# A change to a kernel

A Trainium2 kernel in raw Bass. Each change is traced through the code before it is run; then its result is given, and at the end why.

## The inputs

From the reference program:

~~~python
kernel_name = 'mk_vit_tower_cls_d1_tok_img768_r4_23d01a'
~~~

The reference program's inputs, by name, type and shape:

~~~text
x: float32 [64, 3, 112, 112]
cls_tok: float32 [1, 1, 192]
L0_tok_W: float32 [3840, 192]
L0_tok_b: float32 [192]
L0_tok_gamma: float32 [192]
L0_tok_beta: float32 [192]
L0_attn_Wq: float32 [192, 96]
L0_attn_Wk: float32 [192, 96]
L0_attn_Wv: float32 [192, 192]
L0_attn_Wgk1: float32 [192, 16]
L0_attn_Wgk2: float32 [16, 96]
L0_attn_bgk2: float32 [96]
L0_attn_Wg: float32 [192, 192]
L0_attn_o_norm_w: float32 [16]
L0_attn_Wo: float32 [192, 192]
L0_ffn_f_know: float32 [128, 192, 128]
L0_ffn_r_know: float32 [128, 128, 192]
L0_ffn_W_fk: float32 [192, 64]
L0_ffn_b_fk: float32 [64]
L0_ffn_W_rk: float32 [192, 64]
L0_ffn_b_rk: float32 [64]
L0_ffn_emb_fk: float32 [128, 64]
L0_ffn_emb_rk: float32 [128, 64]
~~~

## The kernel

This version passes the check below. Parts that the changes do not touch are left out, as marked.

~~~python
from contextlib import ExitStack
import numpy as np
import concourse.bass as bass
from concourse import mybir
from concourse.alu_op_type import AluOpType as ALU
ACT = mybir.ActivationFunctionType
F32, BF16 = mybir.dt.float32, mybir.dt.bfloat16
I32, U32, U16 = mybir.dt.int32, mybir.dt.uint32, mybir.dt.uint16
AX = mybir.AxisListType
B, C, HW, PATCH = 64, 3, 112, 16
GRID = HW // PATCH
NPATCH = GRID * GRID
T = NPATCH + 1
D, KD, H = 192, 96, 12
HK, HV = KD // H, D // H
LR = 16
DH = D // 2
PAIRS = B // 2
ROWS = 2 * T
PROWS = 2 * NPATCH
WIN = PATCH + 2
HALF = WIN // 2
KC = C * WIN
XW = HW + 2
EPS = 1e-5
GATE_DIV = 16.0
CLAMP = 43.0 * GATE_DIV
NTOK = B * T
NTILE = NTOK // 128
NN, R, DS, TOPK = 128, 128, 64, 4
GQ = 4
MAXT = (NTOK * TOPK + NN * 127) // 128
NG = -(-MAXT // GQ)
NG += NG % 2
SLOTS = NG * GQ * 128
SH = ((1, 1), (2, 2), (2, 0), (0, 2), (0, 0))
def vit_kernel(nc, x, cls_tok, tok_W, tok_b, tok_gamma, tok_beta, Wq, Wk, Wv, Wgk1, Wgk2, bgk2, Wg,
               o_norm_w, Wo, f_know, r_know, W_fk, b_fk, W_rk, b_rk, emb_fk, emb_rk, out):
    h1_d = nc.dram_tensor("h1_d", [NTOK, D], F32, kind="Internal").ap()
    xs_d = nc.dram_tensor("xs_d", [SLOTS, D], F32, kind="Internal").ap()
    hp_d = nc.dram_tensor("hp_d", [SLOTS, R], F32, kind="Internal").ap()
    hs_d = nc.dram_tensor("hs_d", [SLOTS, R], F32, kind="Internal").ap()
    op_d = nc.dram_tensor("op_d", [SLOTS, D], F32, kind="Internal").ap()
    out_d = out.rearrange("b t d -> (b t) d")
    with ExitStack() as top:
        def sbt(name, shape, dt=F32):
            return top.enter_context(nc.sbuf_tensor(name, shape, dt))
# ... lines 48 to 50 left out
        psum = [top.enter_context(nc.psum_tensor(f"bank{i}", [128, 512], F32)) for i in range(8)]
        sems = {}
        def S(name):
            if name not in sems:
                sems[name] = top.enter_context(nc.semaphore(name))
            return sems[name]
        def hold(eng, name, value, who):
            eng.wait_ge(S(name), value)
            eng.sem_inc(S(f"passed_{who}"), 1)
        K = dict(nc=nc, S=S, hold=hold, know=know, ident=ident, mhalf=mhalf, psum=psum, h1_d=h1_d, xs_d=xs_d,
# ... lines 61 to 64 left out
NCHUNK = (PAIRS - 2) // 2
KCH = 6
NMASK = 9
TAIL = NCHUNK * KCH
def part1(K, x, cls_tok, tok_W, tok_b, tok_gamma, tok_beta, Wq, Wk, Wv, Wgk1, Wgk2, bgk2, Wg, o_norm_w, Wo,
# ... lines 70 to 72 left out
    with ExitStack() as ctx:
        def sb(name, shape, dt=F32):
            return ctx.enter_context(nc.sbuf_tensor(name, shape, dt))
        S, hold = K["S"], K["hold"]
# ... lines 77 to 80 left out
        weff = sb("weff", [2 * KC, HALF, D])
        raw = sb("raw", [KC, 2, GRID, XW])
        img = sb("img", [2 * KC, 2, 2, GRID, HW])
        wq = sb("wq", [DH, 2, KD]); wk = sb("wk", [DH, 2, KD])
        wgk = sb("wgk", [DH, 2, KD]); wgk1T = sb("wgk1T", [LR, 2, DH])
        wgk1 = sb("wgk1", [DH, 2, LR]); wgk2 = sb("wgk2", [LR, KD])
        wv = sb("wv", [DH, 2, D]); wg = sb("wg", [DH, 2, D]); wo = sb("wo", [DH, 2, D])
        onw = sb("onw", [DH, 1]); bgk = sb("bgk", [KD, 1])
        tokb = sb("tokb", [128, D]); gam = sb("gam", [128, D]); bet = sb("bet", [128, D])
        causal = sb("causal", [128, T])
        headm = sb("headm", [KD, H])
        carry = sb("carry", [KD, 2, T])
        s0 = sb("s0", [128, D]); st6 = sb("st6", [128, 2, 6]); mv = sb("mv", [128, 2, 2])
        rs0 = sb("rs0", [128, 1]); rs1 = sb("rs1", [128, 1]); ve = sb("ve", [128, 2])
        xn0 = sb("xn0", [128, D]); xg = sb("xg", [128, D]); xn = sb("xn", [ROWS, D])
        hnT = sb("hnT", [DH, 2, 128])
        zz = sb("zz", [KD, ROWS]); mz = sb("mz", [KD, ROWS]); az = sb("az", [KD, ROWS]); ez = sb("ez", [KD, ROWS])
        lz = sb("lz", [KD, ROWS]); gl = sb("gl", [KD, 2, T]); gs = sb("gs", [KD, 2, T])
        dd = sb("dd", [KD, 2, T]); dc = sb("dc", [KD, 2, T]); eq = sb("eq", [KD, ROWS]); ek = sb("ek", [KD, ROWS])
        qt = sb("qt", [KD, 2, T]); kt = sb("kt", [KD, 2, 2, 64]); qx = sb("qx", [KD, 2, 2, H, T])
        vv = sb("vv", [128, 2, H, 2, HV]); att = sb("att", [128, 2, H, T])
        sq = sb("sq", [T, H * 2 * HV]); ms = sb("ms", [T, H * 2]); mse = sb("mse", [T, H * 2]); rso = sb("rso", [T, H * 2])
        on = sb("on", [T, 2, D]); eg = sb("eg", [DH, 2 * ROWS]); eg1 = sb("eg1", [DH, 2 * ROWS])
        sg = sb("sg", [DH, 2 * ROWS]); gate = sb("gate", [DH, 2, 2, ROWS]); oT = sb("oT", [DH, 2, 2, ROWS])
        ps_tok, ps_T, ps_qkg, ps_vg, ps_sa, ps_sb, ps_o, ps_wo = psum
        block = ctx.enter_context(nc.Block())
        N, DEPTH = PAIRS, 3
        T0 = 6
        def ticks(eng, body):
            for t in range(T0):
                body(t, t % 2, lambda d, t=t: 0 <= t - d < N, t)
            with eng.Fori(0, (N - T0) // 2) as j:
                for u in range(2):
                    body(T0 + u + 2 * j, u, lambda d: True, T0)
            for t in range(N, N + DEPTH):
                body(t, t % 2, lambda d, t=t: 0 <= t - d < N, t)
        @block.sync
        def _(eng):
# ... lines 119 to 132 left out
            def load_pair(i, u, first):
                if not first or i:
                    hold(eng, "img", i * 32, "sp")
                for b in range(2):
                    src = xr[:, :, bass.ds(i * 2 + b, 1), :, :]
                    for c in range(C):
                        p = c * WIN
                        eng.dma_start(raw[p + 1:p + 17, b, :, 1:1 + HW], src[c, :, 0]).then_inc(S("rows"), 16)
                    eng.dma_start(raw[0:KC:WIN, b, 1:GRID, 1:1 + HW],
                                  src[:, PATCH - 1, 0, 0:GRID - 1, :]).then_inc(S("rows"), 16)
                    eng.dma_start(raw[WIN - 1:KC:WIN, b, 0:GRID - 1, 1:1 + HW],
                                  src[:, 0, 0, 1:GRID, :]).then_inc(S("rows"), 16)
                hold(eng, "rows", i * 160 + 160, "sp")
                if not first:
# ... lines 147 to 154 left out
            eng.wait_ge(S("weff_done"), 1)
            eng.wait_ge(S("cst"), 9)
            pads = []
            for dst in (xs_d, hs_d):
# ... lines 159 to 161 left out
            def clear(flat, at, n, m):
                eng.dma_start(flat[:, bass.ds(at, n * m)].rearrange("p (n m) -> p n m", n=n),
                              zeros[:, 0:m].unsqueeze(1).to_broadcast([128, n, m])).then_inc(S("zeroed"), 16)
            with eng.Fori(0, NCHUNK) as j:
                for u in range(2):
# ... lines 167 to 178 left out
            for b in range(2):
                eng.dma_start(h1v[b, 1:T], h_res[b * NPATCH:(b + 1) * NPATCH, :, :]).then_inc(S("h1_out"), 16)
                eng.dma_start(h1v[b, 0:1], h_res[PROWS + b:PROWS + b + 1, :, :]).then_inc(S("h1_out"), 16)
            eng.wait_ge(S("h1_out"), 64)
            eng.wait_ge(S("know_in"), 32 * NCHUNK)
            eng.wait_ge(S("zeroed"), 32 * NCHUNK + 32)
        @block.gpsimd
        def _(eng):
            eng.memset(know[:, 0:5 * HALF * D], 0.0).then_inc(S("cleared"), 1)
            eng.memset(raw[:, :, :, :], 0.0).then_inc(S("img_clear"), 1)
            eng.memset(img[:, :, :, :, :], 0.0).then_inc(S("img_clear"), 1)
            eng.memset(zeros[:, :], 0.0).then_inc(S("cst"), 1)
            eng.memset(mhalf[:, :], -0.5).then_inc(S("cst"), 1)
            eng.memset(ident[:, :], 0.0).then_inc(S("cst"), 1)
            eng.memset(causal[:, :], 0.0).then_inc(S("cst"), 1)
            eng.memset(headm[:, :], 1.0).then_inc(S("cst"), 1)
            eng.memset(carry[:, :, :], 1.0).then_inc(S("cst"), 1)
            eng.memset(kt[:, :, :, :], 0.0).then_inc(S("cst"), 1)
            eng.memset(vv[:, :, :, :, :], 0.0).then_inc(S("cst"), 1)
            eng.memset(hnT[:, :, :], 0.0).then_inc(S("cst"), 1)
            eng.wait_ge(S("cst"), 9)
            done = 0
            def masked(tile, keep, fill, base, step, channel):
                nonlocal done
                if done:
                    eng.wait_ge(S("masks"), done)
                eng.affine_select(out=tile, in_=tile, compare_op=keep, fill=fill, base=base,
                                  pattern=[[step, tile.shape[1]]], channel_multiplier=channel).then_inc(S("masks"), 1)
                done += 1
# ... lines 208 to 215 left out
            eng.memset(carry[:, :, 0:1], 0.0).then_inc(S("masks"), 1)
            eng.memset(carry[:, :, NPATCH:T], 0.0).then_inc(S("masks"), 1)
            eng.wait_ge(S("masks"), NMASK)
            def power(dst, src, n, name):
                eng.tensor_tensor(dst, src, mhalf[0:src.shape[0], 0:n], ALU.pow).then_inc(S(name), 1)
            def tick(t, u, has, first):
                if has(3):
# ... lines 223 to 229 left out
                if has(1):
                    i = t - 1
                    eng.wait_ge(S("qt"), i + 1)
                    if first >= 3:
                        eng.wait_ge(S("scores"), i - 1)
                    for b in range(2):
                        eng.tensor_tensor(qx[:, 1 - u, b, :, :], qt[:, b, :].unsqueeze(1).to_broadcast([KD, H, T]),
                                          headm[:, :].unsqueeze(2).to_broadcast([KD, H, T]),
                                          ALU.mult).then_inc(S("qx"), 1)
            ticks(eng, tick)
        @block.scalar
        def _(eng):
            rowv = lambda v: v.rearrange("(o n) -> o n", o=1)
            for dst, src in ((tokb, tok_b), (gam, tok_gamma), (bet, tok_beta)):
                eng.dma_start(dst[:, :], rowv(src).to_broadcast([128, D])).then_inc(S("ld"), 16)
            eng.dma_start(h_res[PROWS:ROWS, :, :],
                          cls_tok.rearrange("a b d -> a (b d)").unsqueeze(1).to_broadcast([2, PAIRS, D])).then_inc(S("ld"), 16)
            for dst, src in ((wq, Wq), (wk, Wk), (wv, Wv), (wg, Wg), (wo, Wo), (wgk1, Wgk1)):
                eng.dma_start(dst[:, :, :], src.rearrange("(k p) n -> p k n", p=DH)).then_inc(S("ld"), 16)
            eng.dma_start(wgk2[:, :], Wgk2).then_inc(S("ld"), 16)
            eng.dma_start(bgk[:, :], bgk2.rearrange("(p o) -> p o", o=1)).then_inc(S("ld"), 16)
            for h in range(KD // HV):
                eng.dma_start(onw[h * HV:(h + 1) * HV, :], o_norm_w.rearrange("(p o) -> p o", o=1)).then_inc(S("ld"), 16)
            def tick(t, u, has, first):
                if has(1):
                    i = t - 1
                    eng.wait_ge(S("T1"), i + 1)
                    if first >= 2:
                        eng.wait_ge(S("proj"), i)
                    src = ps_T[0:DH, 0:2 * ROWS].rearrange("p (k c) -> p k c", k=2)
                    dst = hnT[:, :, 0:ROWS].rearrange("p k (b t) -> p k b t", b=2)
                    eng.activation(dst[:, :, :, 0:NPATCH], src[:, :, 0:PROWS].rearrange("p k (b t) -> p k b t", b=2),
                                   ACT.Copy).then_inc(S("hnT"), 1)
                    eng.activation(dst[:, :, :, NPATCH], src[:, :, PROWS:ROWS], ACT.Copy).then_inc(S("hnT"), 1)
                if has(3):
                    i = t - 3
                    eng.wait_ge(S("pv"), i + 1)
                    if first >= 4:
                        eng.wait_ge(S("ms"), i)
                    eng.activation(sq[:, :], ps_o[0:T, 0:2 * D], ACT.Square).then_inc(S("sq"), 1)
                if has(1):
                    i = t - 1
                    gk = ps_qkg[0:KD, 2 * ROWS:3 * ROWS]
# ... lines 273 to 285 left out
                    if first >= 2:
                        eng.wait_ge(S("eg1"), i)
                    eng.activation(eg[:, :], ps_vg[0:DH, D:D + 2 * ROWS], ACT.Exp, scale=-1.0).then_inc(S("eg"), 1)
                    if first >= 3:
                        eng.wait_ge(S("pv"), i - 1)
                    for b in range(2):
                        eng.activation(vv[64 * b:64 * b + 64, 1 - u, :, b, :],
                                       ps_vg[64 * b:64 * b + 64, 0:D].rearrange("p (h v) -> p h v", h=H),
                                       ACT.Copy).then_inc(S("vv"), 1)
                    eng.wait_ge(S("dc"), i + 1)
                    if first >= 2:
                        eng.wait_ge(S("qt"), i)
                        eng.wait_ge(S("kt"), i)
                    flat = dc[:, :, :].rearrange("p b t -> p (b t)")
                    eng.activation(ek[:, :], flat, ACT.Exp, scale=-1.0 / GATE_DIV).then_inc(S("ek"), 1)
# ... lines 301 to 303 left out
        def _(eng):
            eng.wait_ge(S("w_in"), 480)
            for n in range(4):
                a = stage[0:2 * KC, 0] if n == 0 else weff[:, :, :]
                if n:
                    eng.wait_ge(S("wsum"), n)
                eng.tensor_tensor(weff[:, :, :], a, stage[0:2 * KC, n + 1], ALU.add).then_inc(S("wsum"), 1)
            eng.wait_ge(S("wsum"), 4)
            eng.wait_ge(S("ld"), 16 * 18)
            eng.wait_ge(S("masks"), NMASK)
            eng.tensor_scalar(wo[:, :, :], wo[:, :, :], onw[:, 0:1], None, ALU.mult).then_inc(S("weff_done"), 1)
            eng.wait_ge(S("w1T"), 1)
            eng.tensor_copy(wgk1T[:, :, :], ps_T[0:LR, 0:D].rearrange("p (k c) -> p k c", k=2)).then_inc(S("w1Tc"), 1)
            eng.wait_ge(S("wgkps"), 1)
            eng.tensor_copy(wgk[:, :, :], ps_T[0:DH, 0:2 * KD].rearrange("p (k c) -> p k c", k=2)).then_inc(S("wgk"), 1)
            def norm_stats(src, rows, l, i):
                eng.bn_stats(st6[0:rows, l, :], src).then_inc(S(f"st{l}"), 1)
                hold(eng, f"st{l}", i + 1, "dve")
                eng.bn_aggr(mv[0:rows, l, :], st6[0:rows, l, :]).then_inc(S(f"mv{l}"), 1)
                eng.wait_ge(S(f"mv{l}"), i + 1)
                eng.tensor_scalar(ve[0:rows, l:l + 1], mv[0:rows, l, 1:2], EPS, None, ALU.add).then_inc(S(f"ve{l}"), 1)
            def tick(t, u, has, first):
                if has(3):
                    i = t - 3
                    eng.wait_ge(S("sq"), i + 1)
                    eng.tensor_reduce(ms[:, :], sq[:, :].rearrange("p (g v) -> p g v", v=HV), AX.X,
                                      ALU.add).then_inc(S("ms"), 1)
                    eng.wait_ge(S("ms"), i + 1)
                    eng.tensor_scalar(mse[:, :], ms[:, :], 1.0 / HV, EPS, ALU.mult, ALU.add).then_inc(S("mse"), 1)
                if has(2):
                    i = t - 2
                    if first >= 4:
                        eng.wait_ge(S("pv"), i - 1)
                    eng.wait_ge(S("scores"), i + 1)
                    for n, bank in enumerate((ps_sa, ps_sb)):
                        eng.tensor_tensor(att[:, u, 6 * n:6 * n + 6, :],
                                          bank[:, 0:300].rearrange("p (h t) -> p h t", h=6),
                                          causal[:, :].unsqueeze(1).to_broadcast([128, 6, T]),
                                          ALU.mult).then_inc(S("att"), 1)
                if has(3):
                    i = t - 3
                    eng.wait_ge(S("rso"), i + 1)
                    if first >= 4:
                        eng.wait_ge(S("T2"), i)
                    eng.tensor_tensor(on[:, :, :].rearrange("p b (h v) -> p h b v", h=H),
                                      ps_o[0:T, 0:2 * D].rearrange("p (h b v) -> p h b v", h=H, b=2),
                                      rso[:, :].rearrange("p (h b) -> p h b", h=H).unsqueeze(3).to_broadcast([T, H, 2, HV]),
                                      ALU.mult).then_inc(S("on"), 1)
                if has(0):
                    i = t
                    eng.wait_ge(S("tok"), i + 1)
                    eng.tensor_tensor(s0[0:PROWS, :], ps_tok[0:PROWS, 0:D], tokb[0:PROWS, :], ALU.add).then_inc(S("s0"), 1)
                    hold(eng, "s0", i + 1, "dve")
                    norm_stats(s0[0:PROWS, :], PROWS, 0, i)
                if has(3):
                    i = t - 3
                    eng.wait_ge(S("T2"), i + 1)
                    if first >= 5:
                        eng.wait_ge(S("wo"), i - 1)
                    src = ps_T[0:DH, 256:256 + 2 * ROWS].rearrange("p (k b t) -> p k b t", k=2, b=2)
                    gv = gate[:, 1 - u, :, :].rearrange("p k (b t) -> p k b t", b=2)
                    dst = oT[:, 1 - u, :, :]
                    eng.tensor_tensor(dst[:, :, 0:PROWS].rearrange("p k (b t) -> p k b t", b=2), src[:, :, :, 0:NPATCH],
                                      gv[:, :, :, 0:NPATCH], ALU.mult).then_inc(S("oT"), 1)
                    eng.tensor_tensor(dst[:, :, PROWS:ROWS], src[:, :, :, NPATCH], gv[:, :, :, NPATCH],
                                      ALU.mult).then_inc(S("oT"), 1)
                if has(0):
                    i = t
                    eng.wait_ge(S("rs0"), i + 1)
                    eng.tensor_scalar(xn0[0:PROWS, :], s0[0:PROWS, :], mv[0:PROWS, 0, 0:1], rs0[0:PROWS, 0:1],
                                      ALU.subtract, ALU.mult).then_inc(S("xn0"), 1)
                    eng.wait_ge(S("xn0"), i + 1)
                    eng.tensor_tensor(xg[0:PROWS, :], xn0[0:PROWS, :], gam[0:PROWS, :], ALU.mult).then_inc(S("xg"), 1)
                    eng.wait_ge(S("xg"), i + 1)
                    eng.tensor_tensor(h_res[0:PROWS, i, :], xg[0:PROWS, :], bet[0:PROWS, :], ALU.add).then_inc(S("h0"), 1)
                    hold(eng, "h0", i + 1, "dve")
                    norm_stats(h_res[0:ROWS, i, :], ROWS, 1, i)
                if has(1):
                    i = t - 1
                    eng.wait_ge(S("zz"), i + 1)
                    eng.tensor_scalar(mz[:, :], zz[:, :], 0.0, None, ALU.min).then_inc(S("mz"), 1)
                    eng.wait_ge(S("mz"), i + 1)
                    eng.wait_ge(S("lz"), i + 1)
                    eng.tensor_tensor(gl[:, :, :].rearrange("p b t -> p (b t)"), mz[:, :], lz[:, :],
                                      ALU.subtract).then_inc(S("gl"), 1)
                    eng.wait_ge(S("gl"), i + 1)
                    eng.tensor_tensor(gl[:, :, 0:1], gl[:, :, 0:1], gl[:, :, NPATCH:T], ALU.add).then_inc(S("gl2"), 1)
                    eng.wait_ge(S("gl2"), i + 1)
                    eng.tensor_tensor_scan(gs[:, :, :].rearrange("p b t -> p (b t)"),
                                           carry[:, :, :].rearrange("p b t -> p (b t)"),
                                           gl[:, :, :].rearrange("p b t -> p (b t)"), 0.0, ALU.mult,
                                           ALU.add).then_inc(S("gs"), 1)
                    eng.wait_ge(S("gs"), i + 1)
                    eng.tensor_tensor(dd[:, :, :], gs[:, :, :], gs[:, :, T // 2 - 1:T // 2].to_broadcast([KD, 2, T]),
                                      ALU.subtract).then_inc(S("dd"), 1)
                    eng.wait_ge(S("dd"), i + 1)
                    if first >= 2:
                        eng.wait_ge(S("eq"), i)
                    eng.tensor_scalar(dc[:, :, :], dd[:, :, :], -CLAMP, CLAMP, ALU.max, ALU.min).then_inc(S("dc"), 1)
                    eng.wait_ge(S("eg"), i + 1)
                    eng.tensor_scalar(eg1[:, :], eg[:, :], 1.0, None, ALU.add).then_inc(S("eg1"), 1)
                if has(0):
                    i = t
                    eng.wait_ge(S("rs1"), i + 1)
                    if first >= 1:
                        eng.wait_ge(S("T1"), i)
                    eng.tensor_scalar(xn[:, :], h_res[0:ROWS, i, :], mv[0:ROWS, 1, 0:1], rs1[0:ROWS, 0:1],
                                      ALU.subtract, ALU.mult).then_inc(S("xn"), 1)
                if has(1):
                    i = t - 1
                    eng.wait_ge(S("eg1"), i + 1)
                    eng.reciprocal(sg[:, :], eg1[:, :]).then_inc(S("sg"), 1)
                    eng.wait_ge(S("ek"), i + 1)
                    if first >= 3:
                        eng.wait_ge(S("scores"), i - 1)
                    eng.tensor_tensor(kt[:, 1 - u, :, 0:T], ps_qkg[0:KD, ROWS:2 * ROWS].rearrange("p (b t) -> p b t", b=2),
                                      ek[:, :].rearrange("p (b t) -> p b t", b=2), ALU.mult).then_inc(S("kt"), 1)
                    eng.wait_ge(S("eq"), i + 1)
                    if first >= 2:
                        eng.wait_ge(S("qx"), 2 * i)
                    eng.scalar_tensor_tensor(out=qt[:, :, :], in0=ps_qkg[0:KD, 0:ROWS].rearrange("p (b t) -> p b t", b=2),
                                             scalar=float(HK) ** -0.5, in1=eq[:, :].rearrange("p (b t) -> p b t", b=2),
                                             op0=ALU.mult, op1=ALU.mult).then_inc(S("qt"), 1)
                    eng.wait_ge(S("sg"), i + 1)
                    eng.wait_ge(S("vv"), 2 * i + 2)
                    eng.tensor_tensor(gate[:, 1 - u, :, :], ps_vg[0:DH, D:D + 2 * ROWS].rearrange("p (k c) -> p k c", k=2),
                                      sg[:, :].rearrange("p (k c) -> p k c", k=2), ALU.mult).then_inc(S("gate"), 1)
                if has(3):
                    i = t - 3
                    eng.wait_ge(S("wo"), i + 1)
                    eng.tensor_tensor(h_res[0:ROWS, i, :], h_res[0:ROWS, i, :], ps_wo[0:ROWS, 0:D],
                                      ALU.add).then_inc(S("h1"), 1)
            ticks(eng, tick)
        @block.tensor
        def _(eng):
# ... lines 439 to 448 left out
            def tick(t, u, has, first):
                if has(1):
                    i = t - 1
                    eng.wait_ge(S("xn"), i + 1)
                    if first >= 2:
                        eng.wait_ge(S("hnT"), 2 * i)
                    for k in range(2):
                        last = eng.transpose(ps_T[0:DH, k * ROWS:(k + 1) * ROWS], xn[:, k * DH:(k + 1) * DH],
                                             ident[0:ROWS, 0:ROWS])
                    last.then_inc(S("T1"), 1)
                if has(3):
                    i = t - 3
                    eng.wait_ge(S("att"), 2 * i + 2)
                    eng.wait_ge(S("vv"), 2 * i + 2)
                    if first >= 4:
                        eng.wait_ge(S("on"), i)
                    for h in range(H):
                        last = eng.matmul(ps_o[0:T, h * 2 * HV:(h + 1) * 2 * HV], att[:, 1 - u, h, :],
                                          vv[:, 1 - u, h, :, :], start=True, stop=True)
                    last.then_inc(S("pv"), 1)
                if has(2):
                    i = t - 2
                    eng.wait_ge(S("qx"), 2 * i + 2)
                    eng.wait_ge(S("kt"), i + 1)
                    if first >= 3:
                        eng.wait_ge(S("att"), 2 * i)
                    for b in range(2):
                        for n, bank in enumerate((ps_sa, ps_sb)):
                            last = eng.matmul(bank[64 * b:64 * b + 64, 0:300], kt[:, u, b, :],
                                              qx[:, u, b, 6 * n:6 * n + 6, :], start=True, stop=True)
                    last.then_inc(S("scores"), 1)
                if has(0):
                    i = t
                    eng.wait_ge(S("img"), 32 * i + 32)
                    if first >= 1:
                        eng.wait_ge(S("s0"), i)
                    for v in range(HALF):
                        lhs = img[:, u, :, :, :].rearrange("p b y w -> p (b y w)")[:, v:v + PATCH * (PROWS - 1) + 1:PATCH]
                        last = eng.matmul(ps_tok[0:PROWS, 0:D], lhs, weff[:, v, :], start=(v == 0), stop=(v == HALF - 1))
                    last.then_inc(S("tok"), 1)
                if has(1):
                    i = t - 1
                    eng.wait_ge(S("hnT"), 2 * i + 2)
                    if first >= 2:
                        eng.wait_ge(S("qt"), i)
                        eng.wait_ge(S("kt"), i)
                    for slot, w in ((2, wgk), (1, wk), (0, wq)):
                        for k in range(2):
                            last = eng.matmul(ps_qkg[0:KD, slot * ROWS:(slot + 1) * ROWS], w[:, k, :], hnT[:, k, 0:ROWS],
                                              start=(k == 0), stop=(k == 1))
                    last.then_inc(S("gkps"), 1)
                    if first >= 2:
                        eng.wait_ge(S("gate"), i)
                        eng.wait_ge(S("vv"), 2 * i)
                    for m in range(2):
                        for k in range(2):
                            eng.matmul(ps_vg[0:DH, D + m * ROWS:D + (m + 1) * ROWS], wg[:, k, m * DH:(m + 1) * DH],
                                       hnT[:, k, 0:ROWS], start=(k == 0), stop=(k == 1))
                    for k in range(2):
                        for b in range(2):
                            last = eng.matmul(ps_vg[64 * b:64 * b + 64, 0:D], hnT[:, k, T * b:T * b + 64],
                                              wv[:, k, :], start=(k == 0), stop=(k == 1))
                    last.then_inc(S("proj"), 1)
                if has(3):
                    i = t - 3
                    hold(eng, "on", i + 1, "pe")
                    if first >= 4:
                        hold(eng, "oT", 2 * i, "pe")
                    for b in range(2):
                        for k in range(2):
                            c = 256 + k * ROWS + b * T
                            last = eng.transpose(ps_T[0:DH, c:c + T], on[:, b, k * DH:(k + 1) * DH], ident[0:T, 0:T])
                    last.then_inc(S("T2"), 1)
                    eng.wait_ge(S("oT"), 2 * i + 2)
                    if first >= 4:
                        eng.wait_ge(S("h1"), i)
                    for k in range(2):
                        last = eng.matmul(ps_wo[0:ROWS, 0:D], oT[:, 1 - u, k, :], wo[:, k, :], start=(k == 0), stop=(k == 1))
                    last.then_inc(S("wo"), 1)
            ticks(eng, tick)
def part2(K, f_know, r_know, W_fk, b_fk, W_rk, b_rk, emb_fk, emb_rk):
    nc, S, hold, know, ident, mhalf, psum = (K[k] for k in ("nc", "S", "hold", "know", "ident", "mhalf", "psum"))
# ... lines 531 to 535 left out
    HT = NT4 // 2
    IDX, EXPS, ZS, REC = 0, 8, 16, 18
    with ExitStack() as ctx:
        def sb(name, shape, dt=F32):
            return ctx.enter_context(nc.sbuf_tensor(name, shape, dt))
# ... lines 541 to 549 left out
        before = sb("before", [128, 128], BF16)
# ... lines 551 to 569 left out
        def ticks(eng, body, depth, n=N, t0=T0):
            for t in range(t0):
                body(t, t % 2, lambda d, t=t: 0 <= t - d < n, t)
            with eng.Fori(0, (n - t0) // 2) as j:
                for u in range(2):
                    body(t0 + u + 2 * j, (t0 + u) % 2, lambda d: True, t0)
            for t in range(n, n + depth):
                body(t, t % 2, lambda d, t=t: 0 <= t - d < n, t)
# ... lines 578 to 587 left out
        def xg_of(r, u):
            return xg[:, u, :, :].rearrange("p q d -> p (q d)")[:, 0:GQ * width_in[r]].rearrange(
                "p (q d) -> p q d", q=GQ)
        def eo_of(r, u):
            return eo[:, u, :, :].rearrange("p q d -> p (q d)")[:, 0:GQ * width_out[r]].rearrange(
                "p (q d) -> p q d", q=GQ)
# ... lines 594 to 600 left out
            def group_rows(dram, g):
                return dram[bass.ds(g * (GQ * 128), GQ * 128), :].rearrange("(q p) d -> p q d", p=128)
# ... lines 603 to 605 left out
                def tick(t, u, has, first, r=r):
                    if has(0):
                        if first >= 2:
                            hold(eng, f"xTp{r}", t - 1, "sp")
                        eng.dma_start(xg_of(r, u), group_rows(sorted_in[r], t)).then_inc(S(f"rows_in{r}{u}"), 16)
                    if has(2):
                        g = t - 2
                        hold(eng, f"eoA{r}", g + 1, "sp")
                        hold(eng, f"eoV{r}", g + 1, "sp")
                        eng.dma_start(group_rows(sorted_out[r], g), eo_of(r, u)).then_inc(S(f"rows_out{r}{u}"), 16)
# ... lines 616 to 622 left out
            def tick(t, u, has, first):
                if has(0):
                    if first >= 2:
                        hold(eng, "y", t - 1, "sp")
                    eng.dma_start(resid[:, u, :], h1_d[bass.ds(t * 128, 128), :]).then_inc(S(f"resid{u}"), 16)
                if has(1):
                    i = t - 1
                    hold(eng, "y", i + 1, "sp")
                    eng.dma_start(out_d[bass.ds(i * 128, 128), :], rows_out[:, 1 - u, :]).then_inc(S(f"out{1 - u}"), 16)
# ... lines 632 to 635 left out
        def _(eng):
# ... lines 637 to 652 left out
            def tick(t, u, has, first):
                if has(0):
                    eng.wait_ge(S("veb"), t + 1)
                    eng.tensor_tensor(rs[:, :], ve[:, :], mhalf[:, 0:1], ALU.pow).then_inc(S("rsb"), 1)
            ticks(eng, tick, 2)
            eng.wait_ge(S("ordered"), 1)
            def scatter(r, u, n_pos, n_rows, row_sem, dram, width):
                hold(eng, f"pos{r}", n_pos, "pool")
                hold(eng, row_sem, n_rows, "pool")
                for j in range(TOPK):
                    eng.indirect_dma_start(
                        out=dram, out_offset=bass.IndirectOffsetOnAxis(ap=posI[:, r, u, j:j + 1], axis=0),
                        in_=rows_out[:, u, 0:width], in_offset=None).then_inc(S(f"scat{r}{u}"), 16)
            def gather(u, dram, width, sem):
                for j in range(TOPK):
                    eng.indirect_dma_start(
                        out=got[:, u, j, 0:width], out_offset=None, in_=dram,
                        in_offset=bass.IndirectOffsetOnAxis(ap=gposI[:, u, j:j + 1], axis=0)).then_inc(S(f"{sem}{u}"), 16)
            def tick(t, u, has, first):
                if has(0):
                    scatter(0, u, t + 1, t + 1, "staged", sorted_in[0], D)
# ... lines 674 to 676 left out
            def tick(t, u, has, first):
                if has(0):
                    hold(eng, "gpos", t + 1, "pool")
                    if first >= 2:
                        hold(eng, "mix", 4 * (t - 1), "pool")
                    gather(u, sorted_out[0], R, "gath")
                if has(1):
                    scatter(1, 1 - u, t, 4 * t, "mix", sorted_in[1], R)
# ... lines 685 to 687 left out
            def tick(t, u, has, first):
                if has(0):
                    hold(eng, "gpos", N + t + 1, "pool")
                    if first >= 2:
                        hold(eng, "y", t - 1, "pool")
                    gather(u, sorted_out[1], D, "gathy")
            ticks(eng, tick, 0)
        @block.scalar
        def _(eng):
# ... lines 697 to 709 left out
            eng.activation(embT[:, :, :], psum[4][:, 0:2 * NN].rearrange("p (r n) -> p r n", r=2),
                           ACT.Copy).then_inc(S("embT"), 1)
            def tick(t, u, has, first):
                if has(2):
                    i = t - 2
                    eng.wait_ge(S("rankp"), i + 1)
                    eng.activation(rank[:, i, :], psum[0][:, 0:2 * NN], ACT.Copy).then_inc(S("rank"), 1)
                if has(1):
                    i = t - 1
# ... lines 719 to 721 left out
                    eng.activation(lg[:, :, :], psum[1][:, 0:2 * NN].rearrange("p (r n) -> p r n", r=2),
                                   ACT.Copy).then_inc(S("lg"), 1)
                if has(0):
                    eng.wait_ge(S("T3"), t + 1)
                    if first >= 1:
                        eng.wait_ge(S("qp"), t)
                    eng.activation(hT2[:, :, :], psum[2][0:DH, 0:256].rearrange("p (k c) -> p k c", k=2),
                                   ACT.Copy).then_inc(S("hT2"), 1)
                    eng.activation(hn2[:, t, :], xn2[:, :], ACT.Copy).then_inc(S("hn2"), 1)
                if has(1):
                    i = t - 1
# ... lines 733 to 749 left out
            def tick(t, u, has, first):
                if has(0):
                    if first >= 2:
                        eng.wait_ge(S(f"scat0{u}"), 64 * (t // 2) if isinstance(t, int) else (t - u) * 32)
                    eng.activation(rows_out[:, u, :], hn2[:, t, :], ACT.Copy).then_inc(S("staged"), 1)
            ticks(eng, tick, 0)
            for r in range(2):
                def tick(t, u, has, first, r=r):
                    if has(0):
# ... lines 759 to 761 left out
                        eng.activation(xT[0:DH if r == 0 else 128, u, 0:512 if r == 0 else 256],
                                       psum[0][0:DH if r == 0 else 128, 0:512 if r == 0 else 256],
                                       ACT.Copy).then_inc(S(f"xTA{r}"), 1)
                    if has(1):
                        g = t - 1
# ... lines 767 to 769 left out
                        eng.activation(eo_of(r, 1 - u)[:, 0:2, :],
                                       psum[2 + 2 * (1 - u)][:, 0:2 * width_out[r]].rearrange("p (q d) -> p q d", q=2),
                                       ACT.Copy).then_inc(S(f"eoA{r}"), 1)
                ticks(eng, tick, 1, NG, G0)
        @block.vector
        def _(eng):
# ... lines 776 to 779 left out
            eng.wait_ge(S("enr"), 1)
            eng.tensor_scalar(einv[:, :], enr[:, :], 1e-8, None, ALU.add).then_inc(S("einv"), 1)
            eng.wait_ge(S("einv"), 1)
            eng.reciprocal(enr[:, :], einv[:, :]).then_inc(S("einv"), 1)
            eng.wait_ge(S("einv"), 2)
            for r in range(2):
                eng.tensor_scalar(emb[:, r, :], emb[:, r, :], enr[:, r:r + 1], None, ALU.mult).then_inc(S("embn"), 1)
            eng.wait_ge(S("cst3"), 3)
            eng.wait_ge(S("h1c"), 16)
            def tick(t, u, has, first):
                if has(0):
# ... lines 791 to 793 left out
                    eng.wait_ge(S("mvb"), t + 1)
                    eng.tensor_scalar(ve[:, :], mv[:, 1:2], EPS, None, ALU.add).then_inc(S("veb"), 1)
                if has(1):
                    i = t - 1
# ... lines 798 to 802 left out
                    eng.wait_ge(S("m8"), 2 * i + 2)
                    eng.tensor_scalar(negm[:, :], m8[:, :, 0], -1.0, None, ALU.mult).then_inc(S("negm"), 1)
                    for r in range(2):
                        eng.max_index(i8[:, r, :], m8[:, r, :], lg[:, r, :]).then_inc(S("idx"), 1)
# ... lines 807 to 811 left out
                if has(0):
# ... lines 813 to 816 left out
                    eng.tensor_scalar(xn2[:, :], h1c[:, t, :], mv[:, 0:1], rs[:, 0:1], ALU.subtract,
                                      ALU.mult).then_inc(S("xn2"), 1)
                if has(1):
                    i = t - 1
# ... lines 821 to 823 left out
                    for r in range(2):
                        for j in range(TOPK):
                            eng.tensor_scalar(oh[:, j, r, :], colb[:, :], rec[:, IDX + 4 * r + j:IDX + 4 * r + j + 1],
                                              None, ALU.is_equal).then_inc(S("oh"), 1)
                    eng.wait_ge(S("e4"), 2 * i + 2)
                    eng.tensor_copy(recs[:, i, :], rec[:, :]).then_inc(S("recs"), 1)
            ticks(eng, tick, 2)
            eng.wait_ge(S("recs"), N)
            e_all = recs[:, :, EXPS:EXPS + 8].rearrange("p n (r j) -> p n r j", r=2)
            eng.tensor_reduce(se[:, :, :], e_all, AX.X, ALU.add).then_inc(S("w"), 1)
            eng.wait_ge(S("w"), 1)
            eng.scalar_tensor_tensor(out=zs[:, :, :], in0=recs[:, :, ZS:REC], scalar=1e-8, in1=se[:, :, :],
                                     op0=ALU.mult, op1=ALU.add).then_inc(S("w"), 1)
            eng.wait_ge(S("w"), 2)
            eng.reciprocal(rw[:, :, :], zs[:, :, :]).then_inc(S("w"), 1)
            eng.wait_ge(S("w"), 3)
            for r in range(2):
                eng.tensor_tensor(wts[:, :, r, :], e_all[:, :, r, :],
                                  rw[:, :, r:r + 1].to_broadcast([128, N, TOPK]), ALU.mult).then_inc(S("w"), 1)
            eng.wait_ge(S("ranku"), N)
            eng.wait_ge(S("rank"), N)
# ... lines 845 to 871 left out
            def positions(r, i, u, i_done):
                eng.wait_ge(S("ro"), N * r + i_done) if i_done is not None or r else None
                eng.tensor_tensor(ro[:, :], rank[:, i, r * NN:(r + 1) * NN], off[:, r, :], ALU.add).then_inc(S("ro"), 1)
                eng.wait_ge(S("ro"), N * r + i + 1)
                for j in range(TOPK):
                    eng.scalar_tensor_tensor(out=pjs[:, j, :], in0=col[:, :],
                                             scalar=recs[:, i, IDX + 4 * r + j:IDX + 4 * r + j + 1], in1=ro[:, :],
                                             op0=ALU.is_equal, op1=ALU.mult,
                                             accum_out=posf[:, j:j + 1]).then_inc(S("pj"), 1)
                eng.wait_ge(S("pj"), 4 * (N * r + i + 1))
                eng.tensor_copy(posI[:, r, u, :], posf[:, :]).then_inc(S(f"pos{r}"), 1)
                eng.tensor_copy(pos_all[:, i, r, :], posf[:, :]).then_inc(S("pall"), 1)
            def tick(t, u, has, first):
                if has(0):
                    if first >= 2:
                        eng.wait_ge(S(f"scat0{u}"), 64 * (t // 2) if isinstance(t, int) else (t - u) * 32)
                    positions(0, t, u, t if first >= 1 else None)
# ... lines 889 to 1046 left out
_INS = ["x", "cls_tok", "L0_tok_W", "L0_tok_b", "L0_tok_gamma", "L0_tok_beta", "L0_attn_Wq", "L0_attn_Wk",
# ... lines 1048 to 1050 left out
_OUTS = [((B, T, D), "float32")]
def kernel(**inputs):
# ... lines 1053 to 1058 left out
    for name in _INS:
        a = _np.ascontiguousarray(inputs[name])
        arrays[f"in_{name}_dram"] = a
        args.append(nc.dram_tensor(f"in_{name}_dram", a.shape, _mybir.dt.from_np(a.dtype), kind="ExternalInput").ap())
    for i, (shape, dtype) in enumerate(_OUTS):
        dt = _mybir.dt.from_np(_np.dtype(dtype))
        args.append(nc.dram_tensor(f"out_{i}_dram", shape, dt, kind="ExternalOutput").ap())
# ... lines 1066 to 1070 left out
~~~

## The check

Each version is built for the chip and then run in the instruction-level simulator with its race detector on. The run must end, and the outputs must be finite and agree with the reference within bounds. A version can fail by a data race, a semaphore race, a deadlock, NaN or inf, wrong values, a read of memory that it has not written, or a refusal by the build. The simulator fills memory that was never written with NaN and refuses most reads of bytes that still belong to an earlier tile.

## Change 1, to the kernel above

~~~diff
--- before.py
+++ after.py
@@ -93,7 +93,7 @@
         s0 = sb("s0", [128, D]); st6 = sb("st6", [128, 2, 6]); mv = sb("mv", [128, 2, 2])
         rs0 = sb("rs0", [128, 1]); rs1 = sb("rs1", [128, 1]); ve = sb("ve", [128, 2])
         xn0 = sb("xn0", [128, D]); xg = sb("xg", [128, D]); xn = sb("xn", [ROWS, D])
-        hnT = sb("hnT", [DH, 2, 128])
+        hnT = sb("hnT", [DH, 2, 2, 64])
         zz = sb("zz", [KD, ROWS]); mz = sb("mz", [KD, ROWS]); az = sb("az", [KD, ROWS]); ez = sb("ez", [KD, ROWS])
         lz = sb("lz", [KD, ROWS]); gl = sb("gl", [KD, 2, T]); gs = sb("gs", [KD, 2, T])
         dd = sb("dd", [KD, 2, T]); dc = sb("dc", [KD, 2, T]); eq = sb("eq", [KD, ROWS]); ek = sb("ek", [KD, ROWS])
@@ -195,7 +195,7 @@
             eng.memset(carry[:, :, :], 1.0).then_inc(S("cst"), 1)
             eng.memset(kt[:, :, :, :], 0.0).then_inc(S("cst"), 1)
             eng.memset(vv[:, :, :, :, :], 0.0).then_inc(S("cst"), 1)
-            eng.memset(hnT[:, :, :], 0.0).then_inc(S("cst"), 1)
+            eng.memset(hnT[:, :, :, :], 0.0).then_inc(S("cst"), 1)
             eng.wait_ge(S("cst"), 9)
             done = 0
             def masked(tile, keep, fill, base, step, channel):
@@ -257,10 +257,9 @@
                     if first >= 2:
                         eng.wait_ge(S("proj"), i)
                     src = ps_T[0:DH, 0:2 * ROWS].rearrange("p (k c) -> p k c", k=2)
-                    dst = hnT[:, :, 0:ROWS].rearrange("p k (b t) -> p k b t", b=2)
-                    eng.activation(dst[:, :, :, 0:NPATCH], src[:, :, 0:PROWS].rearrange("p k (b t) -> p k b t", b=2),
+                    eng.activation(hnT[:, :, :, 0:NPATCH], src[:, :, 0:PROWS].rearrange("p k (b t) -> p k b t", b=2),
                                    ACT.Copy).then_inc(S("hnT"), 1)
-                    eng.activation(dst[:, :, :, NPATCH], src[:, :, PROWS:ROWS], ACT.Copy).then_inc(S("hnT"), 1)
+                    eng.activation(hnT[:, :, :, NPATCH], src[:, :, PROWS:ROWS], ACT.Copy).then_inc(S("hnT"), 1)
                 if has(3):
                     i = t - 3
                     eng.wait_ge(S("pv"), i + 1)
@@ -330,16 +329,6 @@
                                       ALU.add).then_inc(S("ms"), 1)
                     eng.wait_ge(S("ms"), i + 1)
                     eng.tensor_scalar(mse[:, :], ms[:, :], 1.0 / HV, EPS, ALU.mult, ALU.add).then_inc(S("mse"), 1)
-                if has(2):
-                    i = t - 2
-                    if first >= 4:
-                        eng.wait_ge(S("pv"), i - 1)
-                    eng.wait_ge(S("scores"), i + 1)
-                    for n, bank in enumerate((ps_sa, ps_sb)):
-                        eng.tensor_tensor(att[:, u, 6 * n:6 * n + 6, :],
-                                          bank[:, 0:300].rearrange("p (h t) -> p h t", h=6),
-                                          causal[:, :].unsqueeze(1).to_broadcast([128, 6, T]),
-                                          ALU.mult).then_inc(S("att"), 1)
                 if has(3):
                     i = t - 3
                     eng.wait_ge(S("rso"), i + 1)
@@ -355,18 +344,6 @@
                     eng.tensor_tensor(s0[0:PROWS, :], ps_tok[0:PROWS, 0:D], tokb[0:PROWS, :], ALU.add).then_inc(S("s0"), 1)
                     hold(eng, "s0", i + 1, "dve")
                     norm_stats(s0[0:PROWS, :], PROWS, 0, i)
-                if has(3):
-                    i = t - 3
-                    eng.wait_ge(S("T2"), i + 1)
-                    if first >= 5:
-                        eng.wait_ge(S("wo"), i - 1)
-                    src = ps_T[0:DH, 256:256 + 2 * ROWS].rearrange("p (k b t) -> p k b t", k=2, b=2)
-                    gv = gate[:, 1 - u, :, :].rearrange("p k (b t) -> p k b t", b=2)
-                    dst = oT[:, 1 - u, :, :]
-                    eng.tensor_tensor(dst[:, :, 0:PROWS].rearrange("p k (b t) -> p k b t", b=2), src[:, :, :, 0:NPATCH],
-                                      gv[:, :, :, 0:NPATCH], ALU.mult).then_inc(S("oT"), 1)
-                    eng.tensor_tensor(dst[:, :, PROWS:ROWS], src[:, :, :, NPATCH], gv[:, :, :, NPATCH],
-                                      ALU.mult).then_inc(S("oT"), 1)
                 if has(0):
                     i = t
                     eng.wait_ge(S("rs0"), i + 1)
@@ -400,8 +377,6 @@
                     if first >= 2:
                         eng.wait_ge(S("eq"), i)
                     eng.tensor_scalar(dc[:, :, :], dd[:, :, :], -CLAMP, CLAMP, ALU.max, ALU.min).then_inc(S("dc"), 1)
-                    eng.wait_ge(S("eg"), i + 1)
-                    eng.tensor_scalar(eg1[:, :], eg[:, :], 1.0, None, ALU.add).then_inc(S("eg1"), 1)
                 if has(0):
                     i = t
                     eng.wait_ge(S("rs1"), i + 1)
@@ -411,8 +386,22 @@
                                       ALU.subtract, ALU.mult).then_inc(S("xn"), 1)
                 if has(1):
                     i = t - 1
+                    eng.wait_ge(S("eg"), i + 1)
+                    eng.tensor_scalar(eg1[:, :], eg[:, :], 1.0, None, ALU.add).then_inc(S("eg1"), 1)
                     eng.wait_ge(S("eg1"), i + 1)
                     eng.reciprocal(sg[:, :], eg1[:, :]).then_inc(S("sg"), 1)
+                if has(2):
+                    i = t - 2
+                    if first >= 4:
+                        eng.wait_ge(S("pv"), i - 1)
+                    eng.wait_ge(S("scores"), i + 1)
+                    for n, bank in enumerate((ps_sa, ps_sb)):
+                        eng.tensor_tensor(att[:, u, 6 * n:6 * n + 6, :],
+                                          bank[:, 0:300].rearrange("p (h t) -> p h t", h=6),
+                                          causal[:, :].unsqueeze(1).to_broadcast([128, 6, T]),
+                                          ALU.mult).then_inc(S("att"), 1)
+                if has(1):
+                    i = t - 1
                     eng.wait_ge(S("ek"), i + 1)
                     if first >= 3:
                         eng.wait_ge(S("scores"), i - 1)
@@ -424,8 +413,24 @@
                     eng.scalar_tensor_tensor(out=qt[:, :, :], in0=ps_qkg[0:KD, 0:ROWS].rearrange("p (b t) -> p b t", b=2),
                                              scalar=float(HK) ** -0.5, in1=eq[:, :].rearrange("p (b t) -> p b t", b=2),
                                              op0=ALU.mult, op1=ALU.mult).then_inc(S("qt"), 1)
+                if has(3):
+                    i = t - 3
+                    eng.wait_ge(S("T2"), i + 1)
+                    if first >= 5:
+                        eng.wait_ge(S("wo"), i - 1)
+                    src = ps_T[0:DH, 256:256 + 2 * ROWS].rearrange("p (k b t) -> p k b t", k=2, b=2)
+                    gv = gate[:, 1 - u, :, :].rearrange("p k (b t) -> p k b t", b=2)
+                    dst = oT[:, 1 - u, :, :]
+                    eng.tensor_tensor(dst[:, :, 0:PROWS].rearrange("p k (b t) -> p k b t", b=2), src[:, :, :, 0:NPATCH],
+                                      gv[:, :, :, 0:NPATCH], ALU.mult).then_inc(S("oT"), 1)
+                    eng.tensor_tensor(dst[:, :, PROWS:ROWS], src[:, :, :, NPATCH], gv[:, :, :, NPATCH],
+                                      ALU.mult).then_inc(S("oT"), 1)
+                if has(1):
+                    i = t - 1
                     eng.wait_ge(S("sg"), i + 1)
                     eng.wait_ge(S("vv"), 2 * i + 2)
+                    if first >= 3:
+                        eng.wait_ge(S("oT"), 2 * (i - 1))
                     eng.tensor_tensor(gate[:, 1 - u, :, :], ps_vg[0:DH, D:D + 2 * ROWS].rearrange("p (k c) -> p k c", k=2),
                                       sg[:, :].rearrange("p (k c) -> p k c", k=2), ALU.mult).then_inc(S("gate"), 1)
                 if has(3):
@@ -466,6 +471,36 @@
                         last = eng.matmul(ps_o[0:T, h * 2 * HV:(h + 1) * 2 * HV], att[:, 1 - u, h, :],
                                           vv[:, 1 - u, h, :, :], start=True, stop=True)
                     last.then_inc(S("pv"), 1)
+                if has(0):
+                    i = t
+                    eng.wait_ge(S("img"), 32 * i + 32)
+                    if first >= 1:
+                        eng.wait_ge(S("s0"), i)
+                    for v in range(HALF):
+                        lhs = img[:, u, :, :, :].rearrange("p b y w -> p (b y w)")[:, v:v + PATCH * (PROWS - 1) + 1:PATCH]
+                        last = eng.matmul(ps_tok[0:PROWS, 0:D], lhs, weff[:, v, :], start=(v == 0), stop=(v == HALF - 1))
+                    last.then_inc(S("tok"), 1)
+                if has(1):
+                    i = t - 1
+                    eng.wait_ge(S("hnT"), 2 * i + 2)
+                    if first >= 2:
+                        eng.wait_ge(S("qt"), i)
+                        eng.wait_ge(S("kt"), i)
+                    for slot, w in ((2, wgk), (1, wk), (0, wq)):
+                        for k in range(2):
+                            last = eng.matmul(ps_qkg[0:KD, slot * ROWS:(slot + 1) * ROWS], w[:, k, :], hnT[:, k, :, 0:T],
+                                              start=(k == 0), stop=(k == 1))
+                    last.then_inc(S("gkps"), 1)
+                    if first >= 2:
+                        eng.wait_ge(S("gate"), i)
+                        eng.wait_ge(S("vv"), 2 * i)
+                    for m in range(2):
+                        for k in range(2):
+                            eng.matmul(ps_vg[0:DH, D + m * ROWS:D + (m + 1) * ROWS], wg[:, k, m * DH:(m + 1) * DH],
+                                       hnT[:, k, :, 0:T], start=(k == 0), stop=(k == 1))
+                    for k in range(2):
+                        last = eng.matmul(ps_vg[:, 0:D], hnT[:, k, :, :], wv[:, k, :], start=(k == 0), stop=(k == 1))
+                    last.then_inc(S("proj"), 1)
                 if has(2):
                     i = t - 2
                     eng.wait_ge(S("qx"), 2 * i + 2)
@@ -477,38 +512,6 @@
                             last = eng.matmul(bank[64 * b:64 * b + 64, 0:300], kt[:, u, b, :],
                                               qx[:, u, b, 6 * n:6 * n + 6, :], start=True, stop=True)
                     last.then_inc(S("scores"), 1)
-                if has(0):
-                    i = t
-                    eng.wait_ge(S("img"), 32 * i + 32)
-                    if first >= 1:
-                        eng.wait_ge(S("s0"), i)
-                    for v in range(HALF):
-                        lhs = img[:, u, :, :, :].rearrange("p b y w -> p (b y w)")[:, v:v + PATCH * (PROWS - 1) + 1:PATCH]
-                        last = eng.matmul(ps_tok[0:PROWS, 0:D], lhs, weff[:, v, :], start=(v == 0), stop=(v == HALF - 1))
-                    last.then_inc(S("tok"), 1)
-                if has(1):
-                    i = t - 1
-                    eng.wait_ge(S("hnT"), 2 * i + 2)
-                    if first >= 2:
-                        eng.wait_ge(S("qt"), i)
-                        eng.wait_ge(S("kt"), i)
-                    for slot, w in ((2, wgk), (1, wk), (0, wq)):
-                        for k in range(2):
-                            last = eng.matmul(ps_qkg[0:KD, slot * ROWS:(slot + 1) * ROWS], w[:, k, :], hnT[:, k, 0:ROWS],
-                                              start=(k == 0), stop=(k == 1))
-                    last.then_inc(S("gkps"), 1)
-                    if first >= 2:
-                        eng.wait_ge(S("gate"), i)
-                        eng.wait_ge(S("vv"), 2 * i)
-                    for m in range(2):
-                        for k in range(2):
-                            eng.matmul(ps_vg[0:DH, D + m * ROWS:D + (m + 1) * ROWS], wg[:, k, m * DH:(m + 1) * DH],
-                                       hnT[:, k, 0:ROWS], start=(k == 0), stop=(k == 1))
-                    for k in range(2):
-                        for b in range(2):
-                            last = eng.matmul(ps_vg[64 * b:64 * b + 64, 0:D], hnT[:, k, T * b:T * b + 64],
-                                              wv[:, k, :], start=(k == 0), stop=(k == 1))
-                    last.then_inc(S("proj"), 1)
                 if has(3):
                     i = t - 3
                     hold(eng, "on", i + 1, "pe")
~~~

### Trace

**Step 1. The hunks, in order.**
1. `hnT` changes from `[DH, 2, 128]` to `[DH, 2, 2, 64]`: 256 fp32 per partition either way.
2. The Pool memset of `hnT` takes a four-dimensional index and still increments `cst`.
3. The two ACT copies write `hnT[:, :, :, 0:NPATCH]` and `hnT[:, :, :, NPATCH]`.
4. DVE: the `att` block leaves its place after `mse`.
5. DVE: the `oT` block leaves its place after the first `norm_stats`.
6. DVE: `eg1` leaves its place after `dc`.
7. DVE: `eg1` now follows `xn`; `att` follows `sg`.
8. DVE: `oT` follows `qt`; `gate` gains `wait_ge(S("oT"), 2 * (i - 1))` for `first >= 3`.
9. PE: `tok` and `proj` come before `scores`; `hnT` operands are rewritten; V is one 128-partition matmul per k instead of two of 64.
10. PE: the old `tok` and `proj` blocks go.

**Step 2. The contents of `hnT`.** Does each consumer get the same tokens? Image b, token t was at column 50b+t and is now at 64b+t. T1's source in `ps_T` has 98 patch columns, split as (b t), then two class columns. The copies fill t=0..48 and t=49. Q, K, gate-key and Wg read `hnT[:, k, :, 0:T]`, a [96, 2, 50] operand that gives 100 columns in b-then-t order, as before. `zz`, `kt`, `qt` and `gate` therefore see the same layout. Columns 50..63 of each half are zero from the memset and no one rewrites them. `cst` counts zeros, mhalf, ident, causal, headm, carry, kt, vv, hnT = 9, matching the wait of 9. ACT's first write follows T1, hence `xn` and Pool's rs work, which follows the memsets. No unwritten byte is read.

**Step 3. The V matmul.** `ps_vg[:, 0:D]` is 128 partitions by 192 columns, `hnT[:, k, :, :]` gives 2×64 = 128 stationary columns with contiguous strides, and contraction is 96. Rows 64b+t receive image b, as `vv[64 * b:64 * b + 64, ...]` expects. Rows 50..63 and 114..127 become zero; formerly rows 50..63 held image 1's tokens, which the masked `att` removed. Is a stationary operand with two free dimensions legal? An operand is a start address and step/count pairs, up to four dimensions, and these two merge into one run. Moving operands of that form with a flat output already occur in the code (`qx[:, u, b, 6 * n:6 * n + 6, :]`). No printed line shows the builder's check on the stationary side, so a small doubt stays.

**Step 4. Accumulation in `ps_vg`.** Can V's `start=True` spoil the Wg groups in the same bank? The Trainium skill's PSUM page says the starting matmul clears the written-bits of the whole bank over the quadrants written, and not the data. Both Wg groups (m=0,1) have finished k=1 by then. V k=0 overwrites columns 0:192 and k=1 adds there. The Wg sums in columns 192:392 stay intact.

**Step 5. Deadlock, steady tick t.** PE order: T1(t-1), pv(t-3), tok(t), proj(t-1), scores(t-2), T2(t-3), wo(t-3). DVE order: ms, on(t-3), s0(t), h0(t), dc(t-1), xn(t), eg1/sg(t-1), att(t-2), kt/qt(t-1), oT(t-3), gate(t-1), h1(t-3).
- T1 needs xn(t-1); pv needs att(t-3) and on(t-4): all from DVE tick t-1.
- tok needs s0(t-1). proj needs hnT(t-1) from ACT, qt, kt and gate of t-2, vv of t-2: earlier ticks or T1.
- scores needs qx(t-2), made after qt(t-2), and att(t-3): tick t-1.
- T2 needs on(t-3), which DVE does near the top of tick t after sq and rso.
- att needs scores(t-2), reached by PE without anything below att on DVE. kt needs ek, and ACT's ek needs dc(t-1), which is above.
- oT needs T2; wo needs oT(t-3); gate needs sg and vv; h1 needs wo.
No cycle appears. Lines 223–229, 273–285 and 301–303 are left out; the printed ACT waits (`T1`, `proj`, `ms`, `eg1`, `pv`, `dc`, `qt`, `kt`) fit this order.

**Step 6. First and last ticks.** At t=1, PE runs T1(0), tok(1), proj(0), as before. At t=2, proj(1) waits qt≥1, kt≥1, gate≥1, vv≥2, all from DVE and ACT tick 1; scores(0) follows. At t=3, i=2 in `gate`: the new wait is oT≥2, met by oT(0) just above. At t=4, i=3: oT≥4, after oT(1). In the loop at t=10, i=9: oT≥16, pairs 0..7, where pair 7 = t-3. At t=32, i=31: oT≥60, pairs 0..29, and pair 29 is that tick's. At t=33 and 34 there is no has(1). Only DVE raises `oT`, two per pair in order, so no other increment can meet this wait.

**Step 7. The gate buffer.** gate(t-1) and oT(t-3) use the same slot `1 - u`. They are now almost adjacent, so is the read over before the overwrite? The added wait covers both oT instructions of pair t-3. For oT's read of gate(t-3), T2(t-3) follows proj(t-1), which waited gate≥t-1, covering pairs to t-2. For the last pair, gate(31) is written at t=32 and read at t=34. DVE's waits on its own later `ms` increments lie between, and its queue is strict FIFO.

**Step 8. PSUM banks.** `ps_T`: T1 (columns 0:200) and T2 (256:456) share it with ACT's hnT copies and DVE's oT.
- proj's `hnT` wait of 2i+2 precedes T2 on PE, so ACT has finished reading before T2 writes.
- Moving oT below xn removes xn as the order between oT's read and the next T1. But PE waits `oT` at 2i+2 before wo, in the same tick, so T1(t) comes after oT(t-3). That closes it.
- `ps_sa`/`ps_sb`: scores(t-2) waits att 2i, pairs to t-3.
- `ps_qkg`: proj waits qt and kt of t-2; ACT's earlier reads feed those.
- `ps_vg`: gate waits all vv copies, which follow eg on ACT; PE waits gate and vv.
- `ps_o`: on follows sq through rso, and pv waits on(t-4).

**Step 9. Other SBUF reuse.** hnT(t-1) waits proj≥t-1, and V's last matmul carries that increment, after every reader. att slot u waits pv≥i-1, so pair i-2 has been read. kt waits scores≥i-1, and so does Pool's qx write; both hold wherever scores sits in the tick. eg's rewrite waits eg1. sg waits eg1, and gate waits sg. oT's slot waits wo≥i-1 for `first >= 5`; slot reuse begins with pair 2 at t=5.

**Step 10. Weighing.** Every moved block kept its waits, and the lost implicit orders are replaced. The riskiest new access is oT's later read of `ps_T` against the next T1, closed by `eng.wait_ge(S("oT"), 2 * i + 2)` before wo. Next is gate's overwrite, closed by the added wait. The residue is the builder's view of a two-free-dimension stationary operand and the unprinted ACT and Pool lines. The forecast is a pass.

Verdict before the run: it passes the check (chance of passing: 90 in 100).

### Result

The version passed the check.

## Why change 1 passed

A near version failed with a data race:

~~~text
RaceCondition: Single-core race (core 0)
WRITE(gate) without proper synchronization with prior op READ(gate) which is DVE instruction #91, but this WRITE is only synchronized with DVE instructions through #86.
Prior Instruction I-916 : DVE TensorTensor wait:S[T2]>=1 out=[dt.float32@oT_set:[[400, 96], [100, 2], [1, 98]]] in=[dt.float32@bank1_set+256:[[512, 96], [50, 4], [1, 49]], dt.float32@gate_set:[[400, 96], [50, 4], [1, 49]]] op=AluOpType.mult  update:S[oT]++1
[cut]
~~~

From that version to this one:

~~~diff
--- before.py
+++ after.py
@@ -430,4 +430,6 @@
                     eng.wait_ge(S("sg"), i + 1)
                     eng.wait_ge(S("vv"), 2 * i + 2)
+                    if first >= 3:
+                        eng.wait_ge(S("oT"), 2 * (i - 1))
                     eng.tensor_tensor(gate[:, 1 - u, :, :], ps_vg[0:DH, D:D + 2 * ROWS].rearrange("p (k c) -> p k c", k=2),
                                       sg[:, :].rearrange("p (k c) -> p k c", k=2), ALU.mult).then_inc(S("gate"), 1)
~~~

The tightest spot is `gate`. Pair t-1 is written to slot `1 - u` in the tick where the two `oT` multiplies of pair t-3 read that slot.

Before the change, those reads stood ahead of several DVE waits on later DVE work, such as `eng.wait_ge(S("mz"), i + 1)`. These ordered the later gate write after the reads. The change puts `oT` directly before `gate`. The waits left between them are `sg`, raised before `oT`, and `vv`, raised by ACT. Neither shows that the reads have finished.

The added `eng.wait_ge(S("oT"), 2 * (i - 1))` does. At t=3, i=2, it waits for 2, both multiplies of pair 0. `first >= 3` is right because pair 2 is the first to reuse a slot.

The near version lacks only that wait. Its message names WRITE(gate) against READ(gate), DVE #91, with synchronization reaching only #86. The prior instruction waits `S[T2]>=1` and reads `gate_set`, so it is the first `oT` multiply, of pair 0.

The rule: by the message, program order on DVE does not count as ordering a write after an earlier read; a wait that covers the read, or an explicit drain, must.

On a chip. No chip run of this version is shown, and a pass in the simulator leaves that open.

The trace in hindsight. The forecast was right. Step 7 decided it: it asked whether the read is over before the overwrite and closed that with the added wait, whose values step 6 worked out as 2, 4, 16 and 60; these recount correctly. Step 3's doubt about a stationary operand with two free dimensions is settled for the build and simulator by the pass. Step 5 rested partly on left-out ACT and Pool lines, as it said; the pass shows no deadlock there.

To carry over. When a reader is moved next to the same-engine overwrite of its buffer slot, check whether any wait left between them still covers the read, such as one on the read's own semaphore or on later work of that engine; a wait that follows the read but counts work issued before it, as `sg` does here, does not. If none does, the overwrite needs a wait that covers the read, such as one on the reader's own semaphore, counted for that slot's last user, or an explicit drain.
